# A change to a kernel

A Trainium2 kernel in Tile. Each change is traced through the code before it is run; then its result is given, and at the end why.

## The inputs

From the reference program:

~~~python
kernel_name = 'mk_seq_postln_d1_jaxref_r8_8416f4'
_drawn_inputs = setup_inputs
def setup_inputs(seed: int=0):
    np.random.seed(seed)
    _w = jnp.asarray
    def _L0_attn_setup():
        import jax, jax.numpy as jnp
        import numpy as np
        INFTY_APPROX = 1e+30
        ROTARY_BASE = 10000.0
        D_HEAD = 128
        def rope(x, base=ROTARY_BASE):
            *_, length, width = x.shape
            half = width // 2
            positions = jnp.arange(length)[:, None].astype(jnp.float32)
            ang_freqs = jnp.power(base, -jnp.arange(half) / half)[None, :]
            radians = positions * ang_freqs
            cos = jnp.cos(radians).astype(x.dtype)[None, None]
            sin = jnp.sin(radians).astype(x.dtype)[None, None]
            even, odd = jnp.split(x, 2, axis=-1)
            return jnp.concatenate([even * cos - odd * sin, even * sin + odd * cos], axis=-1)
        key = jax.random.key(seed)
        ks = jax.random.split(key, 5)
        B, T, M, H, D = (2, 256, 128, 8, D_HEAD)
        x = jax.random.normal(ks[0], (B, T, M), dtype=jnp.float32)
        scale = M ** (-0.5)
        wq = jax.random.normal(ks[1], (M, H, D), dtype=jnp.float32) * scale
        wk = jax.random.normal(ks[2], (M, H, D), dtype=jnp.float32) * scale
        wv = jax.random.normal(ks[3], (M, H, D), dtype=jnp.float32) * scale
        wo = jax.random.normal(ks[4], (H, D, M), dtype=jnp.float32) * scale
        return {'x': x, 'wq': wq, 'wk': wk, 'wv': wv, 'wo': wo}
    _L0_attn_in = _L0_attn_setup()
    def _L0_ffn_setup():
        import jax, jax.numpy as jnp
        import numpy as np
        EPS = 1e-12
        def rms_norm(t, gamma):
            n = jnp.maximum(jnp.linalg.norm(t, axis=-1, keepdims=True), EPS)
            scale = jnp.sqrt(jnp.asarray(t.shape[-1], t.dtype))
            return t / n * scale * gamma
        key = jax.random.key(seed)
        ks = jax.random.split(key, 4)
        b, s, d = (4, 512, 128)
        e, t = (8, 64)
        hidden = 4 * d
        return {'x': jax.random.normal(ks[0], (b, s, d), dtype=jnp.float32), 'gamma_x': jnp.ones((d,), dtype=jnp.float32), 'gamma_slot': jnp.ones((d,), dtype=jnp.float32), 'slot_embeds': jax.random.normal(ks[1], (e, t, d), dtype=jnp.float32), 'w1': jax.random.normal(ks[2], (d, hidden), dtype=jnp.float32) * (1.0 / np.sqrt(d)), 'w2': jax.random.normal(ks[3], (hidden, d), dtype=jnp.float32) * (1.0 / np.sqrt(hidden))}
    _L0_ffn_in = _L0_ffn_setup()
    _d = {'L0_attn_x': _L0_attn_in['x'], 'L0_attn_wq': _L0_attn_in['wq'], 'L0_attn_wk': _L0_attn_in['wk'], 'L0_attn_wv': _L0_attn_in['wv'], 'L0_attn_wo': _L0_attn_in['wo'], 'L0_ffn_gamma_x': _L0_ffn_in['gamma_x'], 'L0_ffn_gamma_slot': _L0_ffn_in['gamma_slot'], 'L0_ffn_slot_embeds': _L0_ffn_in['slot_embeds'], 'L0_ffn_w1': _L0_ffn_in['w1'], 'L0_ffn_w2': _L0_ffn_in['w2']}
    _x0 = _d['L0_attn_x']
    _d['L0_attn_x'] = jax.random.normal(jax.random.fold_in(jax.random.key(seed), 1), (8, 1024, 128), dtype=_x0.dtype)
    del _x0
    return _d
def setup_inputs(seed=0):
    import zlib
    import numpy as np
    out = dict(_drawn_inputs(seed))
    spreads = {'L0_ffn_gamma_x': (1.0, 0.2), 'L0_ffn_gamma_slot': (1.0, 0.2)}
    factors = {}
    for name, (base, spread) in spreads.items():
        noise = np.random.default_rng([zlib.crc32(name.encode()), seed]).standard_normal(out[name].shape)
        drawn = base * np.exp(spread * noise) if base else spread * noise
        out[name] = jnp.asarray(drawn.astype(out[name].dtype))
    for name, factor in factors.items():
        out[name] = (out[name] * factor).astype(out[name].dtype)
    return out
~~~

## The kernel

This version passes the check below. Lines that stand in the diff are not repeated here, as marked.

~~~python
from contextlib import ExitStack
import numpy as np
import concourse.bass as bass
import concourse.tile as tile
from concourse import mybir
from concourse._compat import with_exitstack
F32 = mybir.dt.float32
F32R = mybir.dt.float32r
BF16 = mybir.dt.bfloat16
AF = mybir.ActivationFunctionType
ALU = mybir.AluOpType
AX = mybir.AxisListType
B, T, M, H = 8, 1024, 128, 8
NB = T // 128
E, ET = 8, 64
HID = 512
@with_exitstack
def attn_ffn_kernel(ctx, tc, x, wq, wk, wv, wo, gamma_x, gamma_slot, slot_embeds, w1, w2,
                    cosd, sind, identd, maskd, out):
    nc = tc.nc
# ... lines 21 to 27 stand in the diff
    def mm(o, a, b, start, stop=False):
        PE.matmul(o, a, b, start=start, stop=stop, skip_group_check=True)
    def mm3(o, a, b, start, stop):
# ... lines 31 to 38 stand in the diff
        S.copy(hi, src)
        V.tensor_tensor(lo, src, f(hi), ALU.subtract)
    def split_p(src, hi, lo):
        S.copy(hi, src)
        G.tensor_tensor(lo, src, f(hi), ALU.subtract)
    ident = const([128, 128], F32, "ident")
    nc.sync.dma_start(ident, identd)
    identb = const([128, 128], BF16, "identb")
    maskb = const([128, 128], BF16, "maskb")
    V.tensor_copy(identb, ident)
    cos2 = const([128, T], F32, "cos2")
    sin2 = const([128, T], F32, "sin2")
    w1h, w1l = const([128, HID], F32R, "w1h"), const([128, HID], F32R, "w1l")
    w2h, w2l = const([128, 4, 128], F32R, "w2h"), const([128, 4, 128], F32R, "w2l")
    seh, sel = const([128, E * ET], F32R, "seh"), const([128, E * ET], F32R, "sel")
    wqk = [(const([128, H * 128], F32R, n + "h"), const([128, H * 128], F32R, n + "l")) for n in ("wq", "wk")]
    Wh, Wl = const([128, H * 128], F32R, "Wh"), const([128, H * 128], F32R, "Wl")
    mhalf = const([128, NB], F32, "mhalf")
# ... lines 57 to 66 stand in the diff
        return t
    xT = {}
    x0 = load_x(0)
    for i, (wsrc, scale) in enumerate(((wq, 1.0 / 128.0), (wk, None))):
        t = wp.tile([128, 2, T], F32, name=f"wload{i}", tag="rot" if i == 0 else "t2")
        t = t[:, 0, :]
        nc.sync.dma_start(t, wsrc.rearrange("m h d -> m (h d)"))
        if scale is not None:
            V.tensor_scalar(t, t, scale, None, ALU.mult)
        split_v(t, wqk[i][0], wqk[i][1])
    nc.sync.dma_start(cos2, cosd)
# ... lines 78 to 84 stand in the diff
        wot = wt[:, 2:4, :].rearrange("p a (b c) -> p (a b) c", c=128)
        wvT = fbuf("wvT")[:, 0:2, :].rearrange("p a c -> p (a c)")
        nc.scalar.dma_start(wvt, wv.rearrange("m h d -> m (h d)"))
        nc.scalar.dma_start(wot, wo.rearrange("h d m -> d h m"))
        for g in range(2):
            p = misc()
            for i in range(4):
                h = 4 * g + i
                PE.transpose(p[:, i * 128:(i + 1) * 128], wvt[:, h * 128:(h + 1) * 128], ident)
            V.tensor_copy(wvT[:, g * 512:(g + 1) * 512], p)
        for g in range(2):
            p = misc()
            for i in range(4):
                h = 4 * g + i
                mm(p[:, i * 128:(i + 1) * 128], wvT[:, h * 128:(h + 1) * 128], wot[:, h, :], i == 0, i == 3)
            split_v(p, Wh[:, g * 512:(g + 1) * 512], Wl[:, g * 512:(g + 1) * 512])
    def setup_ffn():
        fb = fbuf("fset")
        t = fb[:, 0, :]
        nc.sync.dma_start(t, w1)
        split_p(t, w1h, w1l)
        t = fb[:, 1, :].rearrange("p (n c) -> p n c", n=4)
        nc.sync.dma_start(t, w2.rearrange("(n p) d -> p n d", p=128))
        split_p(t, w2h, w2l)
        nc.sync.dma_start(gx, gamma_x.rearrange("(d o) -> d o", o=1))
        nc.sync.dma_start(gs, gamma_slot.rearrange("(d o) -> d o", o=1))
# ... lines 111 to 117 stand in the diff
        G.tensor_tensor(ss[:, 0:4], ss[:, 0:4], mhalf[:, 0:4], ALU.pow)
        for i in range(4):
            V.tensor_scalar(sq[:, i, :], se[:, i, :], ss[:, i:i + 1], None, ALU.mult)
# ... lines 121 to 127 stand in the diff
        split_p(s2, seh, sel)
# ... lines 129 to 148 stand in the diff
        hl = []
        def pe(g, st):
            if not hl:
                hl.append(wp.tile([128, T], F32R, name=f"xTh{b}", tag="xTh", bufs=1))
                hl.append(wp.tile([128, T], F32R, name=f"xTl{b}", tag="xTl", bufs=1))
                xT[b] = hl
            st.append(misc())
            for i in range(4):
                PE.transpose(st[0][:, i * 128:(i + 1) * 128], src()[:, 4 * g + i, :], ident)
        for g in range(2):
            st = []
            cs = slice(g * 512, (g + 1) * 512)
            at(t + g, lambda g=g, st=st: pe(g, st))
            at(t + g + 0.8, lambda cs=cs, st=st: S.copy(hl[0][:, cs], st[0]))
            at(t + g + 1.6, lambda cs=cs, st=st: V.tensor_tensor(hl[1][:, cs], st[0], f(hl[0])[:, cs], ALU.subtract))
    def proj(t0, t1, t2_, t3, b, h):
        hs = slice(h * 128, (h + 1) * 128)
        rt = []
        def pe(i, g, st):
            wh, wl = wqk[i]
            cs = slice(g * 512, (g + 1) * 512)
            st.append(misc())
            mm3(st[0], (wh[:, hs], wl[:, hs]), (xT[b][0][:, cs], xT[b][1][:, cs]), True, True)
        def rot(i, g, st):
            if not rt:
                rt.append(wp.tile([128, 2, T], F32, name=f"rot{b}_{h}", tag="rot", bufs=1))
                rt.append(wp.tile([128, 2, T], F32, name=f"t2{b}_{h}", tag="t2", bufs=1))
            cs = slice(g * 512, (g + 1) * 512)
            V.tensor_tensor(rt[0][:, i, cs], st[0], cos2[:, cs], ALU.mult)
            V.tensor_tensor(rt[1][:, i, cs], st[0], sin2[:, cs], ALU.mult)
        def dma():
            G.dma_start(rt[0][0:64], rt[1][64:128], accum_op=ALU.add)
            G.dma_start(rt[0][64:128], rt[1][0:64], accum_op=ALU.add)
        def shi(i, g):
            if (b, h) not in qk:
                qk[b, h] = (wp.tile([128, 2, T], F32R, name=f"qkh{b}_{h}", tag="qkh", bufs=2),
                            wp.tile([128, 2, T], F32R, name=f"qkl{b}_{h}", tag="qkl", bufs=2))
            cs = slice(g * 512, (g + 1) * 512)
            S.copy(qk[b, h][0][:, i, cs], rt[0][:, i, cs])
        def slo(i, g):
            hi, lo = qk[b, h]
            cs = slice(g * 512, (g + 1) * 512)
            G.tensor_tensor(lo[:, i, cs], rt[0][:, i, cs], f(hi)[:, i, cs], ALU.subtract)
        for n, (g, i) in enumerate(((0, 0), (0, 1), (1, 0), (1, 1))):
            st = []
            t = t0 + n * (t1 - t0) / 4
            at(t, lambda i=i, g=g, st=st: pe(i, g, st))
            at(t + 0.9, lambda i=i, g=g, st=st: rot(i, g, st))
            if n == 3:
                at(t + 2.4, dma)
            t = t2_ + n * (t3 - t2_) / 4
            at(t, lambda i=i, g=g: shi(i, g))
            at(t + 0.8, lambda i=i, g=g: slo(i, g))
    def uproj(t, b, h, g):
        cs = slice(h * 128, (h + 2) * 128)
        st = []
        def pe():
            st.append(misc())
            for i in range(2):
                js = slice((2 * g + i) * 128, (2 * g + i + 1) * 128)
                o = st[0][:, i * 256:(i + 1) * 256]
                mm(o, xT[b][0][:, js], Wh[:, cs], i == 0)
                mm(o, xT[b][0][:, js], Wl[:, cs], False)
                mm(o, xT[b][1][:, js], Wh[:, cs], False, True)
        def hi():
# ... lines 214 to 219 stand in the diff
        at(t, pe)
        at(t + 0.9, hi)
        at(t + 1.7, lo)
    def srows(t0, t1, b, h, c):
        k = 1 + c
        def row(i, t, dt):
            ib = 4 * c + i
            n = (ib + 1) * 128
            hn = n // k
            qs = slice(ib * 128, (ib + 1) * 128)
            w = max(hn, 256)
            p = []
            s = {}
            def pe(g):
                hi, lo = qk[b, h]
                p.append(misc())
                o = p[g][:, 0:w]
                ks = slice(g * hn, g * hn + w)
                mm(o, hi[:, 0, qs], hi[:, 1, ks], True)
                mm(o, hi[:, 0, qs], lo[:, 1, ks], False)
                mm(o, lo[:, 0, qs], hi[:, 1, ks], False, g < k - 1)
                if g == k - 1:
                    mm(p[g][:, hn - 128:hn], identb, maskb, False, True)
            def mx(g):
                if g == 0:
                    s["nm"] = wp.tile([128, 3], F32, name=f"nm{b}_{h}_{ib}", tag="nm", bufs=4)
                    s["l"] = wp.tile([128, 4], F32, name=f"l{b}_{h}_{ib}", tag="l", bufs=4)
                V.tensor_reduce(s["nm"][:, g:g + 1], p[g][:, 0:hn], AX.X, ALU.max, negate=True)
                if g == 1:
                    V.tensor_tensor(s["nm"][:, 2:3], s["nm"][:, 0:1], s["nm"][:, 1:2], ALU.min)
            def ex(g):
                if g == 0:
                    Pt[b, h, ib] = wp.tile([128, n], F32, name=f"P{b}_{h}_{ib}", tag=f"P{ib}", bufs=1)
                m = s["nm"][:, 2 * c:2 * c + 1]
                S.activation(Pt[b, h, ib][:, g * hn:(g + 1) * hn], p[g][:, 0:hn], AF.Exp, bias=m,
                             scale=1.0, accum_out=s["l"][:, g:g + 1])
            def rc():
                l = s["l"]
                if c:
                    V.tensor_tensor(l[:, 2:3], l[:, 0:1], l[:, 1:2], ALU.add)
                V.reciprocal(l[:, 3:4], l[:, 2 * c:2 * c + 1])
            def nrm():
                P = Pt[b, h, ib]
                G.tensor_scalar(P, P, s["l"][:, 3:4], 1.0, ALU.mult, ALU.mult)
            for g in range(k):
                at(t + g * dt / k, lambda g=g: pe(g))
                at(t + g * dt / k + 1.0, lambda g=g: mx(g))
            te = t + (k - 1) * dt / k + 1.9
            for g in range(k):
                at(te + 0.7 * g, lambda g=g: ex(g))
            te += 0.7 * k
            at(te + 0.4, rc)
            at(te + 0.8, nrm)
        wts = [max(2 * (4 * c + i + 1), 3) for i in range(4)]
        tot = float(sum(wts))
        t = t0
        for i in range(4):
# ... lines 277 to 290 stand in the diff
                c0 = 128 * i0
            s = {}
            def pe():
                s["p"] = misc()
                for slot, ib, j in blocks:
# ... lines 296 to 328 stand in the diff
            at(t + AVLAG, pm2)
# ... lines 330 to 571 stand in the diff
    prep_x(-30, 0, lambda: xs[0])
    proj(-28.0, -20.0, -16.0, -8.0, 0, 0)
    at(-20.0, setup_W)
    at(-5.0, setup_ffn)
    seq = [(b, h) for b in range(B) for h in range(H)]
    for n, (b, h) in enumerate(seq):
        t = n * TP
        if h == H - 3 and b + 1 < B:
            at(t, lambda b=b: xload(b + 1))
        if h == H - 2 and b + 1 < B:
            prep_x(t + 0.70 * TP, b + 1, lambda b=b: xs[b + 1])
        if n + 1 < len(seq):
            proj(t, t + 0.58 * TP, t + 0.64 * TP, t + 0.96 * TP, *seq[n + 1])
        if h % 2 == 0:
            for g, o in enumerate((0.27, 0.42, 0.55, 0.62)):
                uproj(t + o * TP, b, h, g)
        srows(t, t + 0.48 * TP, b, h, 0)
        srows(t + 0.5 * TP, t + 0.98 * TP, b, h, 1)
# ... lines 590 to 596 stand in the diff
        'L0_ffn_gamma_slot', 'L0_ffn_slot_embeds', 'L0_ffn_w1', 'L0_ffn_w2']
def _consts():
    f = np.arange(64, dtype=np.float32)
    freq = np.power(np.float32(10000.0), -f / np.float32(64)).astype(np.float32)
    rad = np.arange(T, dtype=np.float32)[None, :] * freq[:, None]
    c, s = np.cos(rad).astype(np.float32), np.sin(rad).astype(np.float32)
    cos2 = np.concatenate([c, c], 0)
    sin2 = np.concatenate([s, -s], 0)
    ident = np.eye(128, dtype=np.float32)
    i = np.arange(128)
    mask = np.where(i[None, :] > i[:, None], np.float32(-1e30), np.float32(0)).astype(mybir.dt.np(BF16))
    return {"cos2": cos2, "sin2": sin2, "identity": ident, "mask": mask}
def kernel(**inputs):
    import concourse.bacc as _bacc
    from concourse.bass_utils import run_bass_kernel_spmd as _run
    nc = _bacc.Bacc("TRN2", target_bir_lowering=False, num_devices=1)
    arrays, args = {}, []
    for name in _INS:
        a = np.ascontiguousarray(inputs[name])
        arrays[f"in_{name}"] = a
        args.append(nc.dram_tensor(f"in_{name}", a.shape, mybir.dt.from_np(a.dtype), kind="ExternalInput").ap())
    for name, a in _consts().items():
        a = np.ascontiguousarray(a)
        arrays[f"c_{name}"] = a
        args.append(nc.dram_tensor(f"c_{name}", a.shape, mybir.dt.from_np(a.dtype), kind="ExternalInput").ap())
    args.append(nc.dram_tensor("out_0", (B, T, M), F32, kind="ExternalOutput").ap())
    with tile.TileContext(nc, schedule_with_timeline_sim=True) as tc:
        attn_ffn_kernel(tc, *args)
    r = _run(nc, [arrays], core_ids=[0])
    return r.results[0]["out_0"]
~~~

## The check

Each version is built for the chip and then run in the instruction-level simulator with its race detector on. The run must end, and the outputs must be finite and agree with the reference within bounds. A version can fail by a data race, a semaphore race, a deadlock, NaN or inf, wrong values, a read of memory that it has not written, or a refusal by the build. The simulator fills memory that was never written with NaN and refuses most reads of bytes that still belong to an earlier tile. Tile gives a tile its slot at its first write; tiles of one tag take their slots in the order in which the code first writes them, while other ready work may be reordered; a deadlock over slots is found when the kernel is built.

## Change 1, to the kernel above

~~~diff
--- before.py
+++ after.py
@@ -21,7 +21,7 @@
     V, S, G, PE = nc.vector, nc.scalar, nc.gpsimd, nc.tensor
     cp = ctx.enter_context(tc.tile_pool(name="cp", bufs=1))
     wp = ctx.enter_context(tc.tile_pool(name="wp", bufs=1))
-    pm = ctx.enter_context(tc.tile_pool(name="pm", bufs=5, space=bass.MemoryType.PSUM))
+    pm = ctx.enter_context(tc.tile_pool(name="pm", bufs=6, space=bass.MemoryType.PSUM))
     ps = ctx.enter_context(tc.tile_pool(name="ps", bufs=1, space=bass.MemoryType.PSUM))
     def const(shape, dt, name):
         return cp.tile(shape, dt, name=name, tag=name)
@@ -31,8 +31,8 @@
         mm(o, a[0], b[0], start)
         mm(o, a[0], b[1], False)
         mm(o, a[1], b[0], False, stop)
-    def misc(dt=F32, name="pm"):
-        return pm.tile([128, 512], dt, name=name, tag="pm")
+    def misc(name="pm"):
+        return pm.tile([128, 512], F32, name=name, tag="pm")
     def f(t):
         return t.bitcast(F32)
     def split_v(src, hi, lo):
@@ -57,10 +57,8 @@
     G.memset(mhalf, -0.5)
     gx = const([128, 1], F32, "gx")
     gs = const([128, 1], F32, "gs")
-    t2h = [const([128, 512], F32R, f"t2h{i}") for i in range(2)]
-    t2l = [const([128, 512], F32R, f"t2l{i}") for i in range(2)]
-    for t in t2h + t2l:
-        V.memset(f(t)[:, 0:128], 0.0)
+    ones = const([128, 128], F32, "ones")
+    V.memset(ones, 1.0)
     def load_x(b):
         t = wp.tile([128, NB, 128], F32, name=f"x{b}", tag="x", bufs=1)
         nc.sync.dma_start(t, x[b].rearrange("(n p) d -> p n d", p=128))
@@ -78,7 +76,7 @@
     nc.sync.dma_start(sin2, sind)
     nc.sync.dma_start(maskb, maskd)
     def fbuf(name):
-        return wp.tile([128, 4, 512], F32, name=name, tag="fb", bufs=2)
+        return wp.tile([128, 4, 512], F32, name=name, tag="Ls", bufs=2)
     def setup_W():
         wt = fbuf("wt")
         wvt = wt[:, 0:2, :].rearrange("p a c -> p (a c)")
@@ -111,7 +109,7 @@
         se = fb[:, 2, :].rearrange("p (n c) -> p n c", n=4)
         nc.sync.dma_start(se, slot_embeds.rearrange("e t d -> (e t) d").rearrange("(n p) d -> p n d", p=128))
         sq = fb[:, 3, :].rearrange("p (n c) -> p n c", n=4)
-        ss = wp.tile([128, NB], F32, name="ss", tag="rs", bufs=2)
+        ss = wp.tile([128, NB], F32, name="ss", tag="ssw", bufs=1)
         V.tensor_tensor(sq, se, se, ALU.mult)
         V.tensor_reduce(ss[:, 0:4], sq, AX.X, ALU.add)
         V.tensor_scalar(ss[:, 0:4], ss[:, 0:4], 1e-24, 1.0 / 128.0, ALU.max, ALU.mult)
@@ -121,7 +119,7 @@
         p = misc()
         for i in range(4):
             PE.transpose(p[:, i * 128:(i + 1) * 128], sq[:, i, :], ident)
-        gg = wp.tile([128, 1], F32, name="gg", tag="nM", bufs=4)
+        gg = wp.tile([128, 1], F32, name="gg", tag="ssw2", bufs=1)
         V.tensor_tensor(gg, gx, gs, ALU.mult)
         s2 = fb[:, 2, :]
         V.tensor_scalar(s2, p, gg, None, ALU.mult)
@@ -129,20 +127,9 @@
     plan = []
     def at(t, fn):
         plan.append((t, len(plan), fn))
-    def combine(l, nm, n, key):
-        m = wp.tile([128, n], F32, name=f"cm{key}", tag="cm", bufs=2)
-        V.tensor_reduce(m, nm, AX.X, ALU.min)
-        e = wp.tile([128, n, 2], F32, name=f"ce{key}", tag="ce", bufs=2)
-        V.tensor_tensor(e, m[:, :, None].to_broadcast([128, n, 2]), nm, ALU.subtract)
-        S.activation(e, e, AF.Exp)
-        V.tensor_tensor(l, l, e, ALU.mult)
-        r = wp.tile([128, n], F32, name=f"cr{key}", tag="cr", bufs=2)
-        V.tensor_reduce(r, l, AX.X, ALU.add)
-        V.reciprocal(r, r)
-        V.tensor_tensor(e, e, r[:, :, None].to_broadcast([128, n, 2]), ALU.mult)
-        return e
     qk = {}
     u = {}
+    uf = {}
     Pt = {}
     Ot = {}
     def prep_x(t, b, src):
@@ -214,6 +201,9 @@
             u[b, h, g] = (wp.tile([128, 2, 256], F32R, name=f"uh{b}_{h}_{g}", tag=f"uh{g}", bufs=1),
                           wp.tile([128, 2, 256], F32R, name=f"ul{b}_{h}_{g}", tag=f"ul{g}", bufs=1))
             S.copy(u[b, h, g][0], st[0].rearrange("p (a c) -> p a c", a=2))
+            if g % 2:
+                uf[b, h, g] = wp.tile([128, 256], F32, name=f"uf{b}_{h}_{g}", tag=f"uf{g}", bufs=1)
+                S.copy(uf[b, h, g], st[0][:, 256:512])
         def lo():
             uh, ul = u[b, h, g]
             V.tensor_tensor(ul, st[0].rearrange("p (a c) -> p a c", a=2), f(uh), ALU.subtract)
@@ -277,14 +267,13 @@
             dt = (t1 - t0) * wts[i] / tot
             row(i, t, dt)
             t += dt
-    ctr = [0]
     def av(t0, t1, b, h, c):
         last = h == H - 1
         def group(jb, t):
             t2 = jb == 4 * c + 2
             if t2:
                 blocks = [(1, 4 * c + 3, jb + 1), (2, jb, jb), (3, 4 * c + 3, jb)]
-                c0 = 128
+                c0 = 256
             else:
                 i0 = max(0, jb - 4 * c)
                 blocks = [(i, 4 * c + i, jb) for i in range(i0, 4)]
@@ -296,33 +285,27 @@
                     PE.transpose(s["p"][:, slot * 128:(slot + 1) * 128], Pt[b, h, ib][:, j * 128:(j + 1) * 128],
                                  ident)
             def hi():
+                s["h"] = wp.tile([128, 512], F32R, name=f"Th{b}_{h}_{jb}", tag="Th", bufs=TB)
+                s["l"] = wp.tile([128, 512], F32R, name=f"Tl{b}_{h}_{jb}", tag="Tl", bufs=TB)
+                S.copy(s["h"][:, c0:512], s["p"][:, c0:512])
                 if t2:
-                    i = ctr[0] % 2
-                    ctr[0] += 1
-                    s["h"], s["l"] = t2h[i], t2l[i]
-                else:
-                    s["h"] = wp.tile([128, 512], F32R, name=f"Th{b}_{h}_{jb}", tag="Th", bufs=3)
-                    s["l"] = wp.tile([128, 512], F32R, name=f"Tl{b}_{h}_{jb}", tag="Tl", bufs=3)
-                S.copy(s["h"][:, c0:512], s["p"][:, c0:512])
+                    s["f"] = wp.tile([128, 128], F32, name=f"Tf{b}_{h}_{jb}", tag="Tf", bufs=2)
+                    S.copy(s["f"], s["p"][:, 128:256])
             def lo():
                 V.tensor_tensor(s["l"][:, c0:512], s["p"][:, c0:512], f(s["h"])[:, c0:512], ALU.subtract)
-            def acc(j, o0, s0, n, stop):
-                uh, ul = u[b, h - h % 2, j // 2]
-                us = slice((h % 2) * 128, (h % 2) * 128 + 128)
-                uh, ul = uh[:, j % 2, us], ul[:, j % 2, us]
-                o = Ot[b, c][:, o0:o0 + n]
-                ph, pl = s["h"], s["l"]
-                mm(o, uh, ph[:, s0:s0 + n], h == 0 and j == 0)
-                mm(o, ul, ph[:, s0:s0 + n], False)
-                mm(o, uh, pl[:, s0:s0 + n], False, stop)
             def pm2():
                 if (b, c) not in Ot:
                     Ot[b, c] = ps.tile([128, 512], F32, name=f"O{b}_{c}", tag=f"O{c}", bufs=1)
+                uh, ul = u[b, h - h % 2, jb // 2]
+                us = slice((h % 2) * 128, (h % 2) * 128 + 128)
+                uh, ul = uh[:, jb % 2, us], ul[:, jb % 2, us]
+                o = Ot[b, c][:, c0:512]
+                ph, pl = s["h"][:, c0:512], s["l"][:, c0:512]
+                mm(o, uh, ph, h == 0 and jb == 0)
+                mm(o, ul, ph, False)
+                mm(o, uh, pl, False)
                 if t2:
-                    acc(jb, 256, 256, 256, False)
-                    acc(jb + 1, 256, 0, 256, last)
-                else:
-                    acc(jb, c0, c0, 512 - c0, False)
+                    mm(Ot[b, c][:, 384:512], uf[b, h - h % 2, (jb + 1) // 2][:, us], s["f"], False, last)
             at(t, pe)
             at(t + 0.8, hi)
             at(t + 1.6, lo)
@@ -330,242 +313,267 @@
         n = 4 * c + 3
         for jb in range(n):
             group(jb, t0 + (t1 - t0) * jb / n)
-    def layernorm_stats(t, y, r):
-        def stats(i):
-            if i == 0:
-                r["st"] = wp.tile([128, NB, 6], F32, name="st", tag="st", bufs=2)
-                r["mv"] = wp.tile([128, NB, 2], F32, name="mv", tag="mv", bufs=2)
-            V.bn_stats(r["st"][:, i, :], y()[:, i, :])
-            V.bn_aggr(r["mv"][:, i, :], r["st"][:, i, :])
-        def add():
-            r["rs"] = wp.tile([128, NB], F32, name="rs", tag="rs", bufs=2)
-            V.tensor_scalar(r["rs"], r["mv"][:, :, 1], 1e-5, None, ALU.add)
-        for i in range(NB):
-            at(t + 0.6 * i, lambda i=i: stats(i))
-        t += 0.6 * NB
-        at(t + 0.4, add)
-        at(t + 0.8, lambda: G.tensor_tensor(r["rs"], r["rs"], mhalf, ALU.pow))
-        return t + 2.0
-    def add_T(t, src, c, res, dst):
-        st = []
-        def pe():
-            st.append(misc())
-            for i in range(4):
-                PE.transpose(st[0][:, i * 128:(i + 1) * 128], src()[:, i * 128:(i + 1) * 128], ident)
-        at(t, pe)
-        at(t + 0.9, lambda: V.tensor_tensor(dst()[:, 4 * c:4 * c + 4, :],
-                                            st[0].rearrange("p (a c) -> p a c", a=4),
-                                            res()[:, 4 * c:4 * c + 4, :], ALU.add))
-    def ffn(b, tO0, tO1, dt):
+    def ffn(b, tO, dt, alt=False, tmid=None):
         r = {}
-        def y():
-            return r["y"]
+        def tl(key, shape, dtype, tag, bufs=1, atag=None, abufs=1):
+            if alt and atag:
+                tag, bufs = atag, abufs
+            r[key] = wp.tile(shape, dtype, name=f"f{b}_{key}", tag=tag, bufs=bufs)
+            return r[key]
         def evac(c):
             if c == 0:
                 r["xr"] = load_x(b)
-                r["y"] = wp.tile([128, NB, 128], F32, name=f"y{b}", tag="y", bufs=1)
-            r["os"] = wp.tile([128, 512], F32, name=f"os{b}_{c}", tag="os", bufs=1)
-            S.copy(r["os"], Ot[b, c])
-        for c, t in ((0, tO0), (1, tO1)):
-            at(t, lambda c=c: evac(c))
-            add_T(t + 0.9, lambda: r["os"], c, lambda: r["xr"], y)
-        t = layernorm_stats(tO1 + 2.5, y, r)
-        def fz0():
-            r["fz"] = fz = wp.tile([128, NB], F32, name=f"fz{b}", tag="fz", bufs=2)
-            V.tensor_tensor(fz, r["rs"], r["rs"], ALU.mult)
-            V.tensor_tensor(fz, fz, r["mv"][:, :, 1], ALU.mult)
+                tl("y", [128, NB, 128], F32, "y", 1, "rot", 1)
+            tl(f"os{c}", [128, 512], F32, "os", OSB)
+            S.copy(r[f"os{c}"], Ot[b, c])
+        def tpe(key, src):
+            r[key] = misc()
+            for i in range(4):
+                PE.transpose(r[key][:, i * 128:(i + 1) * 128], r[src][:, i * 128:(i + 1) * 128], ident)
+        def tadd(key, c, res):
+            cs = slice(4 * c, 4 * c + 4)
+            V.tensor_tensor(r["y"][:, cs, :], r[key].rearrange("p (a c) -> p a c", a=4), r[res][:, cs, :], ALU.add)
+        def stats(c, i):
+            if i == 0:
+                tl(f"st{c}", [128, 4, 6], F32, "st", 2)
+                tl(f"mv{c}", [128, 4, 2], F32, "mv", 4)
+            V.bn_stats(r[f"st{c}"][:, i, :], r["y"][:, 4 * c + i, :])
+            V.bn_aggr(r[f"mv{c}"][:, i, :], r[f"st{c}"][:, i, :])
+        def addeps(c):
+            tl(f"rs{c}", [128, 4], F32, "rs", 4)
+            V.tensor_scalar(r[f"rs{c}"], r[f"mv{c}"][:, :, 1], 1e-5, None, ALU.add)
+        def rstd(c):
+            G.tensor_tensor(r[f"rs{c}"], r[f"rs{c}"], mhalf[:, 0:4], ALU.pow)
+        def apply(c, i):
+            yi = r["y"][:, 4 * c + i, :]
+            V.tensor_scalar(yi, yi, r[f"mv{c}"][:, i, 0:1], r[f"rs{c}"][:, i:i + 1], ALU.subtract, ALU.mult)
+        def norm_t(t, c):
+            for i in range(4):
+                at(t + 0.6 * i, lambda i=i: stats(c, i))
+            at(t + 2.6, lambda: addeps(c))
+            at(t + 3.0, lambda: rstd(c))
+            return t + 4.4
+        def fz0(c):
+            fz = tl(f"fz{c}", [128, 4], F32, "fz", 4)
+            V.tensor_tensor(fz, r[f"rs{c}"], r[f"rs{c}"], ALU.mult)
+            V.tensor_tensor(fz, fz, r[f"mv{c}"][:, :, 1], ALU.mult)
             V.tensor_scalar(fz, fz, 1e-24 / 128.0, None, ALU.max)
-        def x1(i):
-            V.tensor_scalar(r["y"][:, i, :], r["y"][:, i, :], r["mv"][:, i, 0:1], r["rs"][:, i:i + 1],
-                            ALU.subtract, ALU.mult)
-        at(t, fz0)
-        at(t + 0.6, lambda: G.tensor_tensor(r["fz"], r["fz"], mhalf, ALU.pow))
-        for i in range(NB):
-            at(t + 0.7 + 0.3 * i, lambda i=i: x1(i))
-        t += 3.5
+        def fz1(c):
+            G.tensor_tensor(r[f"fz{c}"], r[f"fz{c}"], mhalf[:, 0:4], ALU.pow)
         def zv(c):
             if c == 0:
-                for n in ("zh", "zl"):
-                    r[n] = wp.tile([128, NB, 128], F32R, name=f"{n}{b}", tag=n, bufs=1)
-                for n in ("zTh", "zTl"):
-                    r[n] = wp.tile([128, T], F32R, name=f"{n}{b}", tag=n, bufs=1)
-            r["z", c] = wp.tile([128, 4, 128], F32, name=f"z{b}_{c}", tag="os", bufs=1)
+                tl("zh", [128, NB, 128], F32R, "zh", 1, "t2", 1)
+                tl("zl", [128, NB, 128], F32R, "zl", 1, "xTh", 1)
+            tl(f"z{c}", [128, 4, 128], F32, "os", OSB)
             for j in range(4):
-                i = 4 * c + j
-                V.tensor_scalar(r["z", c][:, j, :], r["y"][:, i, :], r["fz"][:, i:i + 1], None, ALU.mult)
+                V.tensor_scalar(r[f"z{c}"][:, j, :], r["y"][:, 4 * c + j, :], r[f"fz{c}"][:, j:j + 1], None, ALU.mult)
         def zpe(c):
-            r["zp", c] = misc()
+            r[f"zp{c}"] = misc()
             for j in range(4):
-                PE.transpose(r["zp", c][:, j * 128:(j + 1) * 128], r["z", c][:, j, :], ident)
+                PE.transpose(r[f"zp{c}"][:, j * 128:(j + 1) * 128], r[f"z{c}"][:, j, :], ident)
+        def hi(key, src, tag="f"):
+            tl("h" + key, [128, 512], F32R, tag + "h", 2 if tag == "f" else TB, "Th", TB)
+            tl("l" + key, [128, 512], F32R, tag + "l", 2 if tag == "f" else TB, "Tl", TB)
+            S.copy(r["h" + key], src)
+        def lo(key, src, eng):
+            eng.tensor_tensor(r["l" + key], src, f(r["h" + key]), ALU.subtract)
+        def pair(key):
+            return r["h" + key], r["l" + key]
         def zhi(c):
-            S.copy(r["zh"][:, 4 * c:4 * c + 4, :], r["z", c])
-            S.copy(r["zTh"][:, c * 512:(c + 1) * 512], r["zp", c])
+            S.copy(r["zh"][:, 4 * c:4 * c + 4, :], r[f"z{c}"])
+            hi(f"z{c}", r[f"zp{c}"])
         def zlo(c):
-            sl, cs = slice(4 * c, 4 * c + 4), slice(c * 512, (c + 1) * 512)
-            G.tensor_tensor(r["zl"][:, sl, :], r["z", c], f(r["zh"])[:, sl, :], ALU.subtract)
-            V.tensor_tensor(r["zTl"][:, cs], r["zp", c], f(r["zTh"])[:, cs], ALU.subtract)
+            sl = slice(4 * c, 4 * c + 4)
+            G.tensor_tensor(r["zl"][:, sl, :], r[f"z{c}"], f(r["zh"])[:, sl, :], ALU.subtract)
+            lo(f"z{c}", r[f"zp{c}"], V)
+        def lpe(i):
+            r[f"L{i}"] = misc()
+            zh, zl = pair(f"z{i // 4}")
+            ss = slice((i % 4) * 128, (i % 4 + 1) * 128)
+            mm3(r[f"L{i}"], (zh[:, ss], zl[:, ss]), (seh, sel), True, True)
+        def lcp(i):
+            if i % 4 == 0:
+                tl(f"Ls{i // 4}", [128, 4, 512], F32, "Ls", 2, "qkh", 2)
+            S.copy(r[f"Ls{i // 4}"][:, i % 4, :], r[f"L{i}"])
+        def Ls(i):
+            return r[f"Ls{i // 4}"][:, i % 4, :]
+        def lmx(i):
+            if i == 0:
+                tl("nM", [128, NB, 3], F32, "nM", 2)
+            V.tensor_reduce(r["nM"][:, i, 0:1], r[f"L{i}"], AX.X, ALU.max, negate=True)
+            if i == 1:
+                tl("R", [128, 512], F32, "R", 1, "xTl", 1)
+                V.tensor_tensor(r["R"], r["L1"], Ls(0), ALU.max)
+            elif i:
+                V.tensor_tensor(r["R"], r[f"L{i}"], r["R"], ALU.max)
         for c in range(2):
+            t = tO[c]
+            at(t, lambda c=c: evac(c))
+            at(t + 0.9, lambda c=c: tpe(f"ot{c}", f"os{c}"))
+            at(t + 1.8, lambda c=c: tadd(f"ot{c}", c, "xr"))
+            t = norm_t(t + 2.6, c)
+            at(t, lambda c=c: fz0(c))
+            at(t + 0.5, lambda c=c: fz1(c))
+            for i in range(4):
+                at(t + 0.6 + 0.25 * i, lambda c=c, i=i: apply(c, i))
+            t += 2.4
+            if c == 1 and tmid is not None:
+                t = max(t, tmid)
             at(t, lambda c=c: zv(c))
             at(t + 1.0, lambda c=c: zpe(c))
             at(t + 1.8, lambda c=c: zhi(c))
-            at(t + 3.0, lambda c=c: zlo(c))
-            t += 4.5
-        def lpe(n, c):
-            ns, cs = slice(n * 128, (n + 1) * 128), slice(c * 512, (c + 1) * 512)
-            r["L", c] = misc()
-            mm3(r["L", c], (seh[:, ns], sel[:, ns]), (r["zTh"][:, cs], r["zTl"][:, cs]), True, True)
-        def lmx(n, c):
-            if (n, c) == (0, 0):
-                r["ld"] = wp.tile([128, 4, 2], F32, name=f"ld{b}", tag="ld", bufs=2)
-                r["nd"] = wp.tile([128, 4, 2], F32, name=f"nd{b}", tag="nd", bufs=2)
-            V.tensor_reduce(r["nd"][:, n, c:c + 1], r["L", c], AX.X, ALU.max, negate=True)
-        def lex(n, c):
-            if n % 2 == 0 and c == 0:
-                r["D", n // 2] = fbuf(f"D{b}_{n}")
-            S.activation(r["D", n // 2][:, 2 * (n % 2) + c, :], r["L", c], AF.Exp, bias=r["nd"][:, n, c:c + 1],
-                         scale=1.0, accum_out=r["ld"][:, n, c:c + 1])
-        def lnorm(n):
-            for c in range(2):
-                d = r["D", n // 2][:, 2 * (n % 2) + c, :]
-                G.tensor_scalar(d, d, r["ef"][:, n, c:c + 1], 1.0, ALU.mult, ALU.mult)
-        for n in range(4):
-            for c in range(2):
-                at(t, lambda n=n, c=c: lpe(n, c))
-                at(t + 1.1, lambda n=n, c=c: lmx(n, c))
-                at(t + 2.0, lambda n=n, c=c: lex(n, c))
+            at(t + 2.8, lambda c=c: zlo(c))
+            t += 4.4
+            for i in range(4 * c, 4 * c + 4):
+                at(t, lambda i=i: lpe(i))
+                at(t + 1.0, lambda i=i: lcp(i))
+                at(t + 1.7, lambda i=i: lmx(i))
                 t += dt
-        t += 3.0
-        def comb():
-            r["ef"] = combine(r["ld"], r["nd"], 4, f"f{b}")
-        at(t, comb)
-        t += 2.5
-        for n in range(4):
-            at(t + 0.9 * n, lambda n=n: lnorm(n))
-        t += 4.5
-        def dpe(i):
-            r["dp", i] = misc()
-            for n in range(4):
-                d = r["D", n // 2][:, 2 * (n % 2) + i // 4, (i % 4) * 128:(i % 4 + 1) * 128]
-                PE.transpose(r["dp", i][:, n * 128:(n + 1) * 128], d, ident)
-        def hi(key, src, tag="f"):
-            r["h", key] = wp.tile([128, 512], F32R, name=f"h{b}_{key}", tag=tag + "h", bufs=2 if tag == "f" else 3)
-            r["l", key] = wp.tile([128, 512], F32R, name=f"l{b}_{key}", tag=tag + "l", bufs=2 if tag == "f" else 3)
-            S.copy(r["h", key], src)
-        def lo(key, src, eng):
-            eng.tensor_tensor(r["l", key], src, f(r["h", key]), ALU.subtract)
+        t += 2.0
+        def rmax():
+            tl("mc", [128, 4], F32, "mc", 2)
+            V.tensor_reduce(r["mc"], r["rt"].rearrange("p (a c) -> p a c", a=4), AX.X, ALU.max)
+        def bcpe(col):
+            r["mb"] = misc()
+            for k in range(4):
+                mm(r["mb"][:, k * 128:(k + 1) * 128], r[col][:, k:k + 1].to_broadcast([128, 128]), ident,
+                   k == 0, k == 3)
+        def bccp():
+            tl("MB", [128, 512], F32, "MB", 1, "P7", 1)
+            S.copy(r["MB"], r["mb"])
+        at(t, lambda: tpe("rt", "R"))
+        at(t + 0.9, rmax)
+        at(t + 1.8, lambda: bcpe("mc"))
+        at(t + 3.0, bccp)
+        t += 3.8
+        def D(i):
+            return r["ft"][:, i % 4, :]
+        def dsub(i):
+            if i == 0:
+                tl("ft", [128, 4, 512], F32, "ft", 1, "qkl", 2)
+            V.tensor_tensor(D(i), Ls(i), r["MB"], ALU.subtract)
+        def dex(i):
+            S.activation(D(i), D(i), AF.Exp)
+        def dsum(i):
+            if i == 1:
+                G.tensor_tensor(r["R"], D(0), D(1), ALU.add)
+            elif i:
+                G.tensor_tensor(r["R"], r["R"], D(i), ALU.add)
         def spe(i):
             if i == 0:
-                r["acc"] = pm.tile([128, 512], F32, name=f"slp{b}", tag="acc", bufs=1)
-            mm3(r["acc"], (r["zh"][:, i, :], r["zl"][:, i, :]), (r["h", f"d{i}"], r["l", f"d{i}"]), i == 0, i == NB - 1)
+                r["acc"] = misc(name="slp")
+            mm3(r["acc"], (r["zh"][:, i, :], r["zl"][:, i, :]), pair(f"d{i}"), i == 0, i == NB - 1)
         for i in range(NB):
-            at(t, lambda i=i: dpe(i))
-            at(t + 0.9, lambda i=i: hi(f"d{i}", r["dp", i]))
-            at(t + 1.8, lambda i=i: lo(f"d{i}", r["dp", i], V))
-            at(t + 3.2, lambda i=i: spe(i))
+            at(t, lambda i=i: dsub(i))
+            at(t + 0.8, lambda i=i: dex(i))
+            at(t + 1.6, lambda i=i: hi(f"d{i}", D(i)))
+            at(t + 2.4, lambda i=i: lo(f"d{i}", D(i), G))
+            at(t + 3.8, lambda i=i: dsum(i))
+            at(t + 4.4, lambda i=i: spe(i))
             t += dt
-        t += 3.0
-        def sl():
-            r["sh"] = wp.tile([128, 512], F32R, name=f"slh{b}", tag="fh", bufs=2)
-            r["sl"] = wp.tile([128, 512], F32R, name=f"sll{b}", tag="fl", bufs=2)
-            S.activation(r["sh"], r["acc"], AF.Copy, scale=gx)
-        at(t, sl)
-        at(t + 0.9, lambda: V.scalar_tensor_tensor(r["sl"], r["acc"], gx, f(r["sh"]), ALU.mult, ALU.subtract))
-        t += 2.2
+        t += 4.5
+        def cspe():
+            r["cs"] = misc()
+            for k in range(4):
+                mm(r["cs"][:, k:k + 1], r["R"][:, k * 128:(k + 1) * 128], ones[:, 0:1], k == 0, k == 3)
+        def crcp():
+            tl("rc", [128, 4], F32, "mc", 2)
+            V.reciprocal(r["rc"], r["cs"][:, 0:4])
+        def scs():
+            tl("sl", [128, 512], F32, "os", OSB)
+            V.scalar_tensor_tensor(r["sl"], r["acc"], gx, r["MB"], ALU.mult, ALU.mult)
+        at(t, cspe)
+        at(t + 0.7, crcp)
+        at(t + 1.2, lambda: bcpe("rc"))
+        at(t + 2.4, bccp)
+        at(t + 3.2, scs)
+        at(t + 4.1, lambda: hi("s", r["sl"]))
+        at(t + 5.0, lambda: lo("s", r["sl"], V))
+        t += 6.2
         def hpe(k):
             ks = slice(k * 128, (k + 1) * 128)
-            r["hp", k] = misc()
-            mm3(r["hp", k], (w1h[:, ks], w1l[:, ks]), (r["sh"], r["sl"]), True, True)
+            r[f"hp{k}"] = misc()
+            mm3(r[f"hp{k}"], (w1h[:, ks], w1l[:, ks]), pair("s"), True, True)
         def hcp(k):
             if k == 0:
-                r["hs"] = fbuf(f"hp{b}")
-            S.copy(r["hs"][:, k, :], r["hp", k])
+                tl("hid", [128, 4, 512], F32, "ft", 1, "qkl", 2)
+            S.copy(r["hid"][:, k, :], r[f"hp{k}"])
         for k in range(4):
             at(t, lambda k=k: hpe(k))
             at(t + 1.1, lambda k=k: hcp(k))
             t += dt
         t += 1.5
-        at(t, lambda: S.activation(r["hs"], r["hs"], AF.Gelu))
-        t += 5.5
+        at(t, lambda: S.activation(r["hid"], r["hid"], AF.Gelu))
+        t += 5.0
         def ppe(k):
             if k == 0:
-                r["acc"] = pm.tile([128, 512], F32, name=f"pp{b}", tag="acc", bufs=1)
-            mm3(r["acc"], (w2h[:, k, :], w2l[:, k, :]), (r["h", f"g{k}"], r["l", f"g{k}"]), k == 0, k == 3)
+                r["acc"] = misc(name="pp")
+            mm3(r["acc"], (w2h[:, k, :], w2l[:, k, :]), pair(f"g{k}"), k == 0, k == 3)
         for k in range(4):
-            at(t, lambda k=k: hi(f"g{k}", r["hs"][:, k, :]))
-            at(t + 0.9, lambda k=k: lo(f"g{k}", r["hs"][:, k, :], G))
+            at(t, lambda k=k: hi(f"g{k}", r["hid"][:, k, :]))
+            at(t + 0.9, lambda k=k: lo(f"g{k}", r["hid"][:, k, :], G))
             at(t + 2.8, lambda k=k: ppe(k))
             t += dt
         t += 2.5
         def pcp():
-            r["pt"] = wp.tile([128, 512], F32, name=f"pt{b}", tag="os", bufs=1)
+            tl("pt", [128, 512], F32, "os", OSB)
             S.copy(r["pt"], r["acc"])
-        def ptr():
-            r["pp"] = misc()
-            for k in range(4):
-                PE.transpose(r["pp"][:, k * 128:(k + 1) * 128], r["pt"][:, k * 128:(k + 1) * 128], ident)
         at(t, pcp)
-        at(t + 0.9, ptr)
+        at(t + 0.9, lambda: tpe("pp", "pt"))
         at(t + 1.8, lambda: hi("pr", r["pp"]))
         at(t + 2.7, lambda: lo("pr", r["pp"], V))
         t += 1.0
-        def cpe(i):
-            r["C"] = misc()
-            r["C", i] = r["C"]
-            ss = slice(i * 128, (i + 1) * 128)
-            mm3(r["C", i], (r["zTh"][:, ss], r["zTl"][:, ss]), (seh, sel), True, True)
-        def cmx(i):
-            r["nM", i] = wp.tile([128, 3], F32, name=f"nN{b}_{i}", tag="nM", bufs=4)
-            V.tensor_reduce(r["nM", i][:, 0:1], r["C", i], AX.X, ALU.max, negate=True)
         def cex(i):
-            if i % 4 == 0:
-                r["Ec", i // 4] = fbuf(f"Ec{b}_{i}")
-            S.activation(r["Ec", i // 4][:, i % 4, :], r["C", i], AF.Exp, bias=r["nM", i][:, 0:1], scale=1.0,
-                         accum_out=r["nM", i][:, 1:2])
+            S.activation(Ls(i), Ls(i), AF.Exp, bias=r["nM"][:, i, 0:1], scale=1.0, accum_out=r["nM"][:, i, 1:2])
         def crc(i):
-            V.reciprocal(r["nM", i][:, 2:3], r["nM", i][:, 1:2])
+            V.reciprocal(r["nM"][:, i, 2:3], r["nM"][:, i, 1:2])
         def cnr(i):
-            e = r["Ec", i // 4][:, i % 4, :]
-            G.tensor_scalar(e, e, r["nM", i][:, 2:3], 1.0, ALU.mult, ALU.mult)
+            G.tensor_scalar(Ls(i), Ls(i), r["nM"][:, i, 2:3], 1.0, ALU.mult, ALU.mult)
         def etr(c, n):
-            r["ep", n] = misc()
-            for i in range(4):
-                PE.transpose(r["ep", n][:, i * 128:(i + 1) * 128], r["Ec", c][:, i, n * 128:(n + 1) * 128], ident)
+            r[f"ep{n}"] = misc()
+            for i in range(4):
+                PE.transpose(r[f"ep{n}"][:, i * 128:(i + 1) * 128], Ls(4 * c + i)[:, n * 128:(n + 1) * 128], ident)
         def epe(c, n):
             if n == 0:
-                r["acc"] = pm.tile([128, 512], F32, name=f"po{b}_{c}", tag="acc", bufs=1)
+                r["acc"] = misc(name="po")
             ns = slice(n * 128, (n + 1) * 128)
-            mm3(r["acc"], (r["h", "pr"][:, ns], r["l", "pr"][:, ns]), (r["h", f"e{n}"], r["l", f"e{n}"]),
-                n == 0, n == 3)
-        def ocp():
-            r["os"] = wp.tile([128, 512], F32, name=f"of{b}", tag="os", bufs=1)
-            S.copy(r["os"], r["acc"])
+            ph, pl = pair("pr")
+            mm3(r["acc"], (ph[:, ns], pl[:, ns]), pair(f"e{n}"), n == 0, n == 3)
+        def ocp(c):
+            tl(f"of{c}", [128, 512], F32, "os", OSB)
+            S.copy(r[f"of{c}"], r["acc"])
+        def store(c):
+            cs = slice(4 * c, 4 * c + 4)
+            nc.sync.dma_start(out[b].rearrange("(n p) d -> p n d", p=128)[:, cs, :], r["y"][:, cs, :])
         for c in range(2):
             for j in range(4):
                 i = 4 * c + j
-                at(t, lambda i=i: cpe(i))
-                at(t + 1.1, lambda i=i: cmx(i))
-                at(t + 2.0, lambda i=i: cex(i))
-                at(t + 3.0, lambda i=i: crc(i))
-                at(t + 3.4, lambda i=i: cnr(i))
-                t += dt
-            te = t + 2.5
+                at(t, lambda i=i: cex(i))
+                at(t + 1.0, lambda i=i: crc(i))
+                at(t + 1.4, lambda i=i: cnr(i))
+                t += 0.6 * dt
+            te = t + 2.0
             for n in range(4):
                 at(te, lambda c=c, n=n: etr(c, n))
-                at(te + 0.9, lambda n=n: hi(f"e{n}", r["ep", n], "T"))
-                at(te + 1.8, lambda n=n: lo(f"e{n}", r["ep", n], V))
+                at(te + 0.9, lambda n=n: hi(f"e{n}", r[f"ep{n}"], "T"))
+                at(te + 1.8, lambda n=n: lo(f"e{n}", r[f"ep{n}"], V))
                 at(te + 3.2, lambda c=c, n=n: epe(c, n))
                 te += dt
             te += 3.0
-            at(te, ocp)
-            add_T(te + 0.9, lambda: r["os"], c, y, y)
-        t = layernorm_stats(te + 2.5, y, r)
-        for i in range(NB):
-            at(t + 0.3 * i, lambda i=i: x1(i))
-        at(t + 2.4, lambda: nc.sync.dma_start(out[b].rearrange("(n p) d -> p n d", p=128), r["y"]))
-        return t + 3.0
+            at(te, lambda c=c: ocp(c))
+            at(te + 0.9, lambda c=c: tpe(f"ot{c}", f"of{c}"))
+            at(te + 1.8, lambda c=c: tadd(f"ot{c}", c, "y"))
+            tn = norm_t(te + 2.6, c)
+            for i in range(4):
+                at(tn + 0.25 * i, lambda c=c, i=i: apply(c, i))
+            at(tn + 1.6, lambda c=c: store(c))
+            t = max(t, te - 2 * dt)
+        return tn
     TP = 27.0
     AVLAG = 3.2
-    FDT = 2.6
+    FDT = 3.2
+    TB = 3
+    OSB = 2
     xs = {0: x0}
     def xload(b):
         xs[b] = load_x(b)
@@ -590,7 +598,8 @@
         av(t + 0.62 * TP, t + 0.96 * TP, b, h, 0)
         av(t + 1.08 * TP, t + 1.56 * TP, b, h, 1)
         if h == H - 1:
-            ffn(b, t + 1.10 * TP, t + 1.58 * TP + 4.0, FDT if b + 1 < B else 1.6)
+            ffn(b, (t + 1.02 * TP, t + 1.58 * TP + 4.0), FDT if b + 1 < B else 1.6, b + 1 == B,
+                (len(seq) - 1.5) * TP if b + 2 == B else None)
     for _, _, fn in sorted(plan, key=lambda o: o[:2]):
         fn()
 _INS = ['L0_attn_x', 'L0_attn_wq', 'L0_attn_wk', 'L0_attn_wv', 'L0_attn_wo', 'L0_ffn_gamma_x',
~~~

### Trace

1. Hunks in order.
- Pool `pm` goes from bufs 5 to 6; tag "acc" disappears later, and accumulators come from `misc`.
- `misc` loses its dtype argument.
- `t2h`/`t2l` and their memsets go; `ones` is added.
- `fbuf` moves to tag "Ls"; `ss` and `gg` get their own tags.
- `combine` is removed; dict `uf` is added.
- `uproj.hi` copies columns 256:512 into fp32 `uf{g}` for odd g.
- `av`: t2 group has c0 = 256, tags Th/Tl, new Tf, and one fp32 matmul into columns 384:512.
- `ffn` is rewritten: per-half layernorm, logits kept in "Ls", column max `R`, broadcast by matmul, tags os (2), fh/fl (2), ft, MB; `alt` reuses attention tags for the last batch.
- FDT 3.2, TB 3, OSB 2; new `ffn` call with `tmid` for b = 6.

2. PSUM banks. Before: 5 + 1 + O0 + O1 = 8. After: 6 + 2 = 8. It fits.

3. t2 group, c = 0, jb = 2. Slot 1 holds P3 block 3, slot 2 P2 block 2, slot 3 P3 block 2. The three matmuls on columns 256:512 add key block 2 to queries 2 and 3. The fourth uses `uf[b, h - h % 2, 1][:, us]`; columns 256:512 of the uproj tile are i = 1, key block 2g+1 = 3. For c = 1, g = 3 gives block 7. Both g are odd, so `uf` is written. Only columns c0:512 of Th/Tl are written and read.

4. FFN values. `L{i}` is [token, slot]; `R` is the elementwise max over blocks, transposed, reduced to `mc[p,k]` for slot 128k+p. `bcpe` yields out[m,n] = mc[n,k], the slot max on every partition. `cspe` sums `R` over partitions; the groups use disjoint columns with one start, an idiom the Trainium skill's PSUM page gives as working. `scs` applies gx and the reciprocal sum. `dsub(4)` at +12.8 overwrites D(0) after `dsum(1)` at +7.0. The algebra matches the old path. Whether the builder takes a zero-step stationary operand in `bcpe`, the Trainium skill does not say.

5. Tags fh/fl, two slots, plan order: z0, z1, d0..d7, s, g0..g3, pr. z0 is last read by `lpe(3)`, before d0. d2 is written at +8.0, after `spe(0)` at +4.4. `s` is dead after `hpe(3)`, before g1. pr stays live while e tiles use Th/Tl. No three are live together. Tag os: os0, z0, os1, z1, sl, pt, of0, of1, each short-lived.

6. Does a long-lived accumulator in tag pm starve the six slots? `slp` lives from `spe(0)` to `scs`, about 33 units. Tile takes slots from a free pool, so five remain. Other tiles live roughly 1 to 4 units; score tiles are freed by `ex`. `mb` is needed while `slp` is held, and one free slot serves it. The pressure resembles the old 5 + 1 split.

7. Timeline for b < 7, T0 the start of head 7. c = 0: evac at T0+27.5, `zv(0)` at +36.9, `lpe(0..3)` from +41.3. c = 1: evac at +46.7, `zv(1)` at +56.1, `lpe(4)` from +60.5, loop ends +73.3. D loop +79.1 to +104.7, hidden +115 to +128, `cex(0)` near +150.7, c = 1 starts near +169.8, `store(1)` near +204. The next batch evacuates at +243.5, so y, Ls, zh and ft are free by then. `load_x` (tag x, one slot): `xr` is last read by `tadd` at +48.5; `xload` comes at T0+162.

8. `tmid` for b = 6: 62.5 × 27 = 1687.5, with T0 = 55 × 27 = 1485. So `zv(1)` moves to 1687.5, delay 146 units. After it: `lpe(4)` 1691.9, loop ends 1704.7, D loop 1710.5 to 1736.1, `scs` 1743.8, `pcp` about 1781, `of0` about 1808, `of1` about 1827, store about 1836.

9. Batch 7: T0 = 1701, evac(0) 1728.5, evac(1) 1747.7, dt 1.6. It overlaps batch 6. Each tag is checked.
- y → "rot": last rot tile is proj(7,7), read by `slo` up to about 1699. Free.
- zh → "t2", free after that proj's DMA. zl → "xTh" at `zlo(0)` 1740.7; xT[7] last read by that proj near 1686 and uproj at 1690.7. R → "xTl", likewise free.
- `load_x(7)` for `xr`: batch 6's `xr` died at 1533.5, xs[7] after prep_x near 1453.
- Ls → "qkh" (2 slots): Ls0 first written at `lcp(0)`, 1743.3; qk[7,7] is last read by srows ending 1727.5. 4×512 fp32 equals 2×1024, 8 KiB. ft and hid → "qkl", two slots.
- MB → "P7": [128,512] within 1024 columns. `bccp` near 1773; P7 last transposed by the t2 group near 1741. Two MB tiles in one slot: the first is last read by `dsub(7)` before the second `bccp`.
- nM (2 slots): batch 6 and batch 7 each hold one. mc (2): short. st (2): last read by `bn_aggr(3)` within 2 units. mv, rs, fz have 4 slots; batch 6's fz1 and mv1 end at `zv(1)` and `apply`. os: batch 6 `sl` 1743.8 to 1745.6, batch 7 z0 1737.9 to 1740.7, os1 1747.7: at most two.

10. Th/Tl, three slots, in the overlap: can four be live? Batch 7: z0 written 1739.7, last read `lpe(3)` 1747.1; av(7,7,1) groups every 1.85 units from 1730.2 to 1741.3, each live from +0.8 to `pm2` at +3.2. At 1739.7: group 4 (start 1737.6, live to 1740.8) and z0. At 1740.2 group 5 makes three. At 1742.1 group 6 takes group 4's slot. z1 at 1758.9 to 1766.3. D loop from about 1773.7: hi at +1.6, `spe` at +4.4, stride 1.6; d2's write at +4.8 follows `spe(0)`, so at most two live. It ends 1786.5, `s` at 1795.1, `hpe` 1797.2 to 1802.

11. Batch 6's e tiles: `cex` loop from 1782.1, te = 1791.8; hi e_n at 1792.7+3.2n, `epe` at 1795.0+3.2n. One e tile at a time plus `s`. Batch 7: hpe ends 1803.6, gelu 1805.1, g loop from 1810.1: g live 2.8 units at stride 1.6, two at once, g3 dies 1817.7. Batch 6 c = 1: t about 1801.2, te 1810.9; e tiles live 1811.8–1814.1, 1815.0–1817.3. At 1811.8: g0, g1, e0, three. g2 at 1813.3 follows `ppe(0)` at 1812.9. At 1814.9 g3 follows `epe` 1814.1 and `ppe(1)` 1814.5. Then pr from 1820.8 stays, e3 of batch 6 at 1821.4–1823.7, batch 7's e tiles from about 1826, two live plus pr. The maximum is three, each slot freed by work earlier in plan order.

12. PSUM in the overlap holds two accumulators; four slots serve tiles of about 2 units. SBUF: zTh/zTl and t2 constants leave, Ls plus ft is 24 KiB against fb's 16; the total is not formed here, and the net change is about 1.3 KiB.

13. No certain fault was found. The riskiest spot is Th/Tl at exactly three live tiles near 1812–1815, closed by `at(t + 2.8, ... ppe(k))` preceding the next `hi`. Residual risks are SBUF space, the broadcast operand and pm slot pressure. The forecast is a pass.

Verdict before the run: it passes the check (chance of passing: 66 in 100).

### Result

The version passed the check.

## Why change 1 passed

A near version deadlocked:

~~~text
DeadlockException: Deadlock detected!
Tile f7_MB_24008 (needed by I-24009, InstTensorCopy from kernel.py::443) is waiting for a slot of tag 'xTl' of pool 'wp' (bufs=1); all of that tag's slots are held by f7_R_23909.
If the tiles on a line above must be live at the same time, raise bufs= for their tag or give some of them another tag.
  line 632, in kernel: with tile.TileContext(nc, schedule_with_timeline_sim=True) as tc:
~~~

From that version to this one:

~~~diff
--- before.py
+++ after.py
@@ -440,5 +440,5 @@
                    k == 0, k == 3)
         def bccp():
-            tl("MB", [128, 512], F32, "MB", 1, "xTl", 1)
+            tl("MB", [128, 512], F32, "MB", 1, "P7", 1)
             S.copy(r["MB"], r["mb"])
         at(t, lambda: tpe("rt", "R"))
@@ -600,5 +600,5 @@
         if h == H - 1:
             ffn(b, (t + 1.02 * TP, t + 1.58 * TP + 4.0), FDT if b + 1 < B else 1.6, b + 1 == B,
-                (len(seq) - 1.5) * TP if False else None)
+                (len(seq) - 1.5) * TP if b + 2 == B else None)
     for _, _, fn in sorted(plan, key=lambda o: o[:2]):
         fn()
~~~

The weakest place is the tag reuse under `alt` for batch 7. The rule comes from the message: tiles that must be live together cannot share a tag with `bufs=1`.

`R` takes the single "xTl" slot at `lmx(1)` and is not finished after `tpe("rt", "R")`: `dsum` rewrites it with `G.tensor_tensor(r["R"], D(0), D(1), ALU.add)`, and `cspe` reads it last. `D(i)` comes from `dsub`, which reads `r["MB"]`. So MB must be written before `R` can be released.

The near version had `tl("MB", [128, 512], F32, "MB", 1, "xTl", 1)`. The copy in `bccp` (I-24009) then waits for f7_MB_24008's slot, held by f7_R_23909, whose release needs that copy. Tile found the cycle while building, so no program existed.

The passing line names "P7". Its last attention tile is last read by the transposes of the t2 group of `av` for head 7, at plan time 1741.3, before `bccp` at 1772.9; no head follows. The two MB tiles share that slot in turn: `dsub(7)` at 1784.9 is the last reader of the first, and the second `bccp` comes at 1793.4. [128, 512] fits within P7's 1024 columns. Batches 0 to 6 use the separate tags "R" and "MB". The second hunk turns on `tmid`, which only delays batch 6 from `zv(1)` onward; it does not touch the cycle between batch 7's `R` and MB that the message names. The pass is a simulator result; a chip run is not run.

The trace in hindsight. Step 9 decided it: it placed `R` on "xTl" and MB on "P7" and found both free, without stating that they are live together.

Step 6, "about 33 units": `slp` lives 28.9 (83.46 to 112.36). Step 6, "Other tiles live roughly 1 to 4 units": the accumulators `pp` and `po` also come from `misc` and live 12.5 and 12.6 units at dt 3.2. Step 9, "prep_x near 1453": it starts at 54 × 27 + 18.9 = 1476.9. Step 7, "`cex(0)` near +150.7": 150.96; hence step 11's "1782.1", "1791.8" and "1810.9" are 1782.4, 1792.1 and 1811.2, its "1801.2" is 1801.5, its times for batch 6's e tiles are about 0.3 early, and step 7's "+169.8" is 170.04. The Th/Tl maximum stays three.

Step 12 did not form the SBUF total. The result settles SBUF space, pm slot pressure and the build's acceptance of the broadcast operand in `bcpe`.

To carry over. When a change moves tiles onto borrowed one-slot tags, find each tile's last reader, later rewrites under the same name included, and check that no tile waiting for that slot feeds that reader.
